# A change to a kernel

A Trainium2 kernel in raw Bass. Each change is traced through the code before it is run; then its result is given, and at the end why.

## The inputs

The reference program's inputs, by name, type and shape:

~~~text
x: float32 [6250, 256]
src: int32 [100000]
dst: int32 [100000]
L0_gnn_W0: float32 [256, 256]
L0_gnn_b0: float32 [256]
L0_gnn_g0: float32 [256]
L0_gnn_beta0: float32 [256]
L0_gnn_W1: float32 [256, 256]
L0_gnn_b1: float32 [256]
L0_gnn_g1: float32 [256]
L0_gnn_beta1: float32 [256]
L0_mix_w_qkv: float32 [768, 256, 5]
L0_mix_bn_gamma: float32 [768]
L0_mix_bn_beta: float32 [768]
L0_mix_w_dw: float32 [768, 1, 5]
L0_mix_w_pw: float32 [768, 32, 1]
L0_mix_w_res: float32 [256, 512, 1]
L0_mix_b_res: float32 [256]
L0_ffn_W_fx: float32 [256, 512]
L0_ffn_b_fx: float32 [512]
L0_ffn_W_x: float32 [256, 512]
L0_ffn_b_x: float32 [512]
L0_ffn_W_slice: float32 [64, 64]
L0_ffn_b_slice: float32 [64]
L0_ffn_W_q: float32 [64, 64]
L0_ffn_W_k: float32 [64, 64]
L0_ffn_W_v: float32 [64, 64]
L0_ffn_W_out: float32 [512, 256]
L0_ffn_b_out: float32 [256]
L0_ffn_temperature: float32 [1, 8, 1, 1]
~~~

## The kernel

This version passes the check below. Parts that the changes do not touch are left out, as marked.

~~~python
import concourse.bass as bass
from concourse import mybir
from contextlib import ExitStack
F32 = mybir.dt.float32
BF16 = mybir.dt.bfloat16
I32 = mybir.dt.int32
U16 = mybir.dt.uint16
ALU = mybir.AluOpType
ACT = mybir.ActivationFunctionType
AX = mybir.AxisListType
N, D = 6250, 256
P = 128
PT, NT = 125, 50
E = 100000
EQ = E // PT
NCK = 8
PADKEY = 480.0
GRP = 8
NGA = 784
NGRP = NGA // GRP
QS = 4
QS_LOG = 2
NSL = 992
NQ = NSL // QS
SUM_BANKS = (3, 4, 5, 7)
SB = len(SUM_BANKS)
IDLE_LOG = 12
IDLE_STEP = 82
assert 0 <= 50 * IDLE_STEP * NQ - NQ * 2 ** IDLE_LOG < 2 ** IDLE_LOG
NSG = NSL // GRP
NPK = 3
ROUND = 16
PACK = 4
RG = 4
UNR = 5
NM = NT // 2
EARLY = (0, 3)
XR = 4
LN_Z, LN_X = 13, 27
SLOTS = 2 * (NM - 1) + 13
TABLE_PARTS = [slice(0, 10), slice(10, 20), slice(20, 30), slice(30, 40), slice(40, 45), slice(45, 50)]
X_PARTS = [slice(5 * k, 5 * k + 5) for k in range(10)]
ROW_PARTS = [slice(0, 10), slice(10, 20), slice(20, 35), slice(35, 50)]
CH3 = 3 * D
NG = 16
H, HD, G = 8, 64, 64
HG = H * G
LN_EPS = 1e-5
MAXN = 0.9999899864196777
ATANH_MAXN = 6.102372169494629
PARTS = (slice(0, 112), slice(112, PT))
def rows_dma(eng, dst, src, sem):
    for p in PARTS:
        eng.dma_start(dst[p], src[p]).then_inc(sem, 16)
GRAM_TILES = dict(zip([(level, back) for level in range(8, 14) for back in range(2)],
                      ((0, 1), (1, 6), (6, 8), (8, 13), (13, 16), (16, 21), (21, 25), (25, 30), (30, 35), (35, 40), (40, 45), (45, 50))))
HIN = 6
NORM_FIRST = 12
NORM_TILES = dict(zip(GRAM_TILES, ((12, 14), (14, 20), (20, 22), (22, 28), (28, 31), (31, 37), (37, 41), (41, 47), (47, 50), (50, 50), (50, 50), (50, 50))))
class Order:
    def __init__(self, eng, sem):
        self.eng, self.sem, self.count = eng, sem, 0
    def link(self, ins):
        ins.then_inc(self.sem, 1)
        self.count += 1
        self.eng.wait_ge(self.sem, self.count)
    def link_all(self, instructions):
        for ins in instructions:
            self.mark(ins)
        self.wait()
    def mark(self, ins):
        ins.then_inc(self.sem, 1)
        self.count += 1
    def wait(self):
        self.eng.wait_ge(self.sem, self.count)
    def turn(self):
        self.eng.sem_clear(self.sem)
        self.count = 0
def run_tiles(eng, order, step, n, lag):
    peel = lag + 2 + (lag % 2)
    for i in range(peel):
        step(i, i % 2)
    with eng.Fori(0, (n - peel) // 2) as j:
        if order:
            order.turn()
        step(j * 2 + peel, 0)
        step(j * 2 + (peel + 1), 1)
    for i in range(n, n + lag):
        step(i, i % 2)
def at_slot(i, k):
    t, odd = divmod(i - k, 2)
    return t if not odd and 0 <= t < NM else None
def parity_count(t, l):
    return t // 2 + 1 + (NM + 1 - t % 2) // 2 * l
def window(step, slot, early):
    rounds = NSL // ROUND
    for i in range(early):
        slot(i)
    for r in range(rounds):
        step(r)
        if early + r < SLOTS:
            slot(early + r)
    for i in range(early + rounds, SLOTS):
        slot(i)
def tile_at(i, lag):
    return i - lag if 0 <= i - lag < NT else None
def slots_of(l):
    return NT + (LN_X + 4 if l == 1 else LN_Z + 1)
def group_due(i, lag):
    g, rest = divmod(i - lag, 10)
    return g if rest == 0 and 0 <= g < NT // 10 else None
def roots_due(i, l):
    first = min(max((i - (LN_Z - 2)) // 10 + 1, 0), NT // 10)
    second = min(max((i - (LN_X - 2)) // 10 + 1, 0), NT // 10) if l == 1 else 0
    return 1 + NT // 10 * l + first + second
def h_bank(a, l):
    return 3 if a % 2 == 0 and (l == 0 or a < 26) else 7
def live(i, lag, n=NT):
    if isinstance(i, int):
        return i - lag if 0 <= i - lag < n else None
    return i - lag
def gps_kernel(nc, a, out):
    ctx = ExitStack()
    with ctx:
        def sb(name, shape, dt=F32):
            return ctx.enter_context(nc.sbuf_tensor(name, shape, dt))
        def sem(name):
            return ctx.enter_context(nc.semaphore(name))
        x_d = a["x"].rearrange("(p t) c -> p t c", t=NT)
        out_d = out.rearrange("(p t) c -> p t c", t=NT)
        table = [nc.dram_tensor(f"table{l}", (N, D), F32, kind="Internal").ap() for l in range(2)]
        table_d = [t.rearrange("(p t) c -> p t c", t=NT) for t in table]
        mix_d = nc.dram_tensor("mix_rows", (N, D), F32, kind="Internal").ap().rearrange("(p t) c -> p t c", t=NT)
        nodes_all = sb("nodes", [P, NT * D])
        nodes = nodes_all[0:PT, :].rearrange("p (t c) -> p t c", c=D)
        big = sb("big", [P, 2 * NT * 257])
# ... lines 137 to 144 left out
        arena_b = sb("arena_b", [P, 16 * 257 + 2 * GRP * PT])
        def carve(arena, at, shape, dt=F32, parts=P):
            n = 1
            for s in shape:
                n *= s
            words = n if dt in (F32, I32) else (n + 1) // 2
            v = arena[0:parts, at:at + words]
            if dt != F32:
                v = v.bitcast(dt)
            if len(shape) == 2:
                v = v.rearrange("p (a b) -> p a b", b=shape[1])
            elif len(shape) == 3:
                v = v.rearrange("p (a b c) -> p a b c", b=shape[1], c=shape[2])
            return v, at + words
# ... lines 159 to 191 left out
        ident = sb("ident", [P, P])
# ... lines 193 to 252 left out
        wqkv_w, o = carve(arena_b, 2 * D + 4 * PT, [2, CH3])
        wqkv_w_flat = arena_b[:, o - 2 * CH3:o]
        wblock_w, o = carve(arena_b, o, [6, P])
        wblock_w_flat = arena_b[:, o - 6 * P:o]
        wres_w, o = carve(arena_b, o, [4, D])
        wres_w_flat = arena_b[:, o - 4 * D:o]
        bres_w, o = carve(arena_b, o, [D], F32, PT)
        qbias_w, o = carve(arena_b, o, [CH3], BF16, 3)
        assert o <= 16 * 257 + 2 * GRP * PT - 2 * D
        ffw = big[0:PT, :].rearrange("p (h t c) -> p t h c", h=2, c=257)[:, :, :, 0:D]
        w_fx, o = carve(arena_a, 0, [2, HG])
        w_out, o = carve(arena_a, o, [H, D], F32, HD)
        wx_stage, o = carve(arena_a, o, [2, HG])
        beta_row = arena_a[0:1, o - 2 * HG:o - HG]
        b_fx, o = carve(arena_a, o, [HG], F32, 1)
        wc, o = carve(arena_b, 2 * D + 4 * PT, [2, HG])
        lrows_at = 2 * D + 4 * PT
        wxT_flat = arena_b[:, o:o + 4 * D]
        wxT, _ = carve(arena_b, o, [4, D])
        xl_ring, o = carve(arena_b, o, [XR, 257], F32, PT)
        xlT_ring, o = carve(arena_b, o, [2, PT])
        ew_ring, o = carve(arena_b, o, [3, HG], F32, PT)
        th_ring, o = carve(arena_b, o, [2, D], F32, PT)
        assert o <= 16 * 257 + 2 * GRP * PT - 2 * D
        lsplit, o = carve(arena_b, lrows_at, [4, HG], F32, 3)
        lsplit_bf, o = carve(arena_b, o, [3, HG], BF16, 3)
        lbrow, o = carve(arena_b, o, [HG], F32, 3)
        bo_row, o = carve(arena_b, o, [D], F32, 3)
        assert o <= 16 * 257 + 2 * GRP * PT - 4 * D
        wT_ring, o = carve(arena_b, 0, [8, PT])
        m_out, _ = carve(arena_b, 16 * 257 + 2 * GRP * PT - 4 * D, [4, D])
        tok, o = carve(arena_b, 0, [4, 257])
        tokT, o = carve(arena_b, o, [2, HG])
        osT = tokT.rearrange("p a b -> p (a b)")[0:HD, :].rearrange("p (h c) -> p h c", c=P)
        stok, o = carve(arena_b, o, [HG], F32, HD)
        attnT = stok
        qT, o = carve(arena_b, o, [HG], F32, HD)
        kT, o = carve(arena_b, o, [HG], F32, HD)
        vv, o = carve(arena_b, o, [HG], F32, HD)
# ... lines 292 to 305 left out
        ps = ctx.enter_context(nc.psum_tensor("ps", [P, 8, 512], F32))
        sems = {}
        def s(name):
            if name not in sems:
                sems[name] = sem(name)
            return sems[name]
# ... lines 312 to 316 left out
        def run_halves(v, width, gap):
            g = v[:, 0:width].rearrange("p (g c) -> p g c", c=2 * gap)
            return g[:, :, 0:gap], g[:, :, gap:2 * gap]
        block = ctx.enter_context(nc.Block())
        @block.sync
        def _(sp):
# ... lines 323 to 352 left out
            def tell_landed(l, grp):
                slot = grp % RG
                per_layer = (NGRP - slot + RG - 1) // RG
                sp.wait_ge(s(f"gathered{slot}"), (grp // RG + 1 + per_layer * l) * (16 * GRP))
                sp.sem_inc(s("landed"), GRP)
# ... lines 358 to 373 left out
                def load_rows(k, l=l):
                    rows_dma(sp, nodes[:, ROW_PARTS[k], :], table_d[l][:, ROW_PARTS[k], :], s(f"rows_back{k}"))
# ... lines 376 to 388 left out
                    def load_mix(k):
                        rows_dma(sp, mixo[:, 10 * k:10 * k + 10, :], mix_d[:, 10 * k:10 * k + 10, :], s(f"mix_back{k}"))
                    def load_x(k):
                        if k >= 5:
                            sp.wait_ge(s(f"nodes_back{k - 5}"), 64)
                        sp.wait_ge(s("u_ready"), NT + X_PARTS[k].stop)
                        rows_dma(sp, nodes[:, X_PARTS[k], :], x_d[:, X_PARTS[k], :], s(f"nodes_back{k % 5}"))
# ... lines 396 to 412 left out
            for k in range(5):
                sp.wait_ge(s("out_ready"), 10 * (k + 1))
                rows_dma(sp, out_d[:, 10 * k:10 * k + 10, :], nodes[:, 10 * k:10 * k + 10, :], s("out_stored"))
            sp.wait_ge(s("out_stored"), 160)
# ... lines 417 to 419 left out
        def _(pool):
# ... lines 421 to 441 left out
            def gather_group(l, grp):
                slot = grp % RG
                if grp >= RG:
                    pool.wait_ge(s("slots_free"), (grp - RG + 1) + (NGRP - RG) * l)
                for k in range(GRP):
                    n = grp * GRP + k
                    pool.indirect_dma_start(
                        gat[:, GRP * slot + k, 0:D], None, table[l],
                        bass.IndirectOffsetOnAxis(ap=s_dst[:, n:n + 1], axis=0)).then_inc(s(f"gathered{slot}"), 16)
# ... lines 451 to 466 left out
            def post_slot(i):
                c = tile_at(i, LN_X + 2)
                if c is not None:
                    pool.wait_ge(s("recip_ready"), c + 1)
                    w = ew_ring[:, c % 3, :].rearrange("p (h g) -> p h g", g=G)
                    pool.tensor_tensor(w, w, head8[:, c % 2, 2, :].unsqueeze(2).to_broadcast([PT, H, G]), ALU.mult).then_inc(s("w_ready"), 1)
                b = tile_at(i, LN_Z)
                if b is not None:
                    for k, ts in enumerate(X_PARTS):
                        if b == ts.start:
                            pool.wait_ge(s(f"nodes_back{k % 5}"), 64 + 32 * (k // 5))
                    pool.wait_ge(s("mix_scaled"), b + 1)
                    pool.tensor_tensor(mixo[:, b, :], mixo[:, b, :], nodes[:, b, :], ALU.add).then_inc(s("base_made"), 1)
                b = tile_at(i, LN_Z + 2)
                if b is not None:
                    pool.wait_ge(s("silu_made"), b + 1)
                    pool.wait_ge(s("base_made"), b + 1)
                    pool.tensor_tensor(nodes[:, b, :], acc[:, b, 0:D], mixo[:, b, :], ALU.add).then_inc(s("x2_made"), 1)
            for i in range(slots_of(1)):
                post_slot(i)
        @block.scalar
        def _(act):
# ... lines 489 to 510 left out
            def normalize(first, stop):
                for t in range(first, stop):
                    act.activation(nodes[:, t, :], nodes[:, t, :], ACT.Identity, bias=lnst[:, t, 1:2], scale=lnst[:, t, 0:1]).then_inc(s("xn_ready"), 1)
            normalize(0, NORM_FIRST)
            act.wait_ge(s("means_summed"), 1)
# ... lines 516 to 556 left out
            for l in range(2):
                def onehots(r, l=l):
                    for grp in (2 * r, 2 * r + 1):
                        made = (grp - RG + 1) * (GRP // QS) + NQ * l
                        if made > 0:
                            act.wait_ge(s("agg_made"), made)
                        for k in range(GRP):
                            ins = act.activation(away[:, k, :], iota_row[:, :], ACT.Abs, bias=s_row[:, grp * GRP + k:grp * GRP + k + 1])
                        ao.link(ins)
                        ao.link(act.activation(onehot[:, GRP * (grp % RG):GRP * (grp % RG + 1), :], away, ACT.Relu, scale=-1.0, bias=ones[:, 0:1]))
                        act.sem_inc(s("onehot_ready"), 1)
                def load_rows(t, l=l):
                    act.dma_start(hin_w[:, t % 2, :], table_d[0][:, NM * l + t, :]).then_inc(s(f"hin_loaded{t % 2}"), 16)
# ... lines 570 to 633 left out
                        ao.link(act.activation(junk[:, 0:CH3], cat[:, t % 3, 0:CH3], ACT.Square, accum_out=c(t, 0)))
                act.wait_ge(s("row_ready"), 1)
                act.wait_ge(s("ring_free"), l + 1)
                act.wait_ge(s(f"table{l}_stored"), 160 if l == 0 else 32 * len(TABLE_PARTS))
                load_rows(0)
                load_rows(1)
                window(onehots, mix_slot, EARLY[l])
                act.sem_inc(s("mix_tiles_done"), 1)
                def post_slot(i, l=l):
                    c = tile_at(i, LN_X + 3) if l == 1 else None
                    if c is not None:
                        act.wait_ge(s("w_ready"), c + 1)
                        act.activation(ffw[:, c, :, :], ew_ring[:, c % 3, :].rearrange("p (a b) -> p a b", a=2), ACT.Copy).then_inc(s("w_kept"), 1)
                    c = tile_at(i, LN_X) if l == 1 else None
                    if c is not None:
                        act.wait_ge(s("xl_turned"), c + 1)
                        if c >= 1:
                            act.wait_ge(s("logits_made"), c)
                        act.activation(xlT_ring, ps[:, 5, 0:2 * PT].rearrange("p (k c) -> p k c", k=2), ACT.Copy).then_inc(s("xlT_ready"), 1)
                    a = tile_at(i, 0)
                    if a is not None:
                        act.wait_ge(s("u_turned"), a + (NT * l + 1))
                        if a >= 2:
                            act.wait_ge(s("h_made"), a + (NT * l - 1))
                        act.activation(uT_ring[:, 2 * (a % 2):2 * (a % 2) + 2, :],
                                       ps[:, 6, 0:D].rearrange("p (k c) -> p k c", k=2)[:, :, 0:PT], ACT.Copy).then_inc(s("uT_ready"), 1)
                    b = tile_at(i, LN_Z - 1) if l == 1 else None
                    if b is not None:
                        if b == 0:
                            act.wait_ge(s("nf_ready"), 1)
                        if b % 10 == 0:
                            act.wait_ge(s(f"mix_back{b // 10}"), 32)
                        act.activation(mixo[:, b, :], mixo[:, b, :], ACT.Copy, scale=nf2[:, b:b + 1]).then_inc(s("mix_scaled"), 1)
                    c = tile_at(i, LN_X + 1) if l == 1 else None
                    if c is not None:
                        act.wait_ge(s("shifted"), c + 1)
                        act.activation(ew_ring[:, c % 3, :], ew_ring[:, c % 3, :], ACT.Exp).then_inc(s("exp_done"), 1)
                    b = tile_at(i, LN_Z)
                    if b is not None:
                        act.wait_ge(s("z_ready"), b + (NT * l + 1))
                        if l == 0:
                            act.activation(nodes[:, b, :], acc[:, b, 0:D], ACT.Silu).then_inc(s("silu_done"), 1)
                        else:
                            if b >= 2:
                                act.wait_ge(s("silu_made"), b - 1)
                            act.activation(th_ring[:, b % 2, :], acc[:, b, 0:D], ACT.Tanh).then_inc(s("tanh_done"), 1)
                    a = tile_at(i, 1)
                    if a is not None:
                        act.wait_ge(s("h_made"), a + (NT * l + 1))
                        act.activation(acc[:, a, 0:D], ps[0:PT, h_bank(a, l), 0:D], ACT.Copy).then_inc(s("h_kept"), 1)
                    if l == 1 and i == 1:
                        act.wait_ge(s("norm2_ready"), 2)
                        ao.link(act.activation(mean[:, :], fac[:, :], ACT.Sqrt))
                        act.activation(nf2[:, :], mean[:, :], ACT.Tanh).then_inc(s("ftanh_ready"), 1)
                    if l == 1 and i == 3:
                        act.wait_ge(s("bx_turned"), 1)
                        act.activation(b_x8T[:, :], ps[0:HD, 4, 0:H], ACT.Copy).then_inc(s("bxT_ready"), 1)
                    if l == 1 and i == 15:
                        for k in range(2):
                            act.wait_ge(s("wx_turned"), k + 1)
                            act.activation(wxT_flat[:, k * 512:(k + 1) * 512], ps[:, k, :], ACT.Copy).then_inc(s("wxT_ready"), 1)
                    for lag in (LN_Z - 2, LN_X - 2)[0:l + 1]:
                        g = group_due(i, lag)
                        if g is not None:
                            act.wait_ge(s("var_ready"), roots_due(i, l))
                            act.activation(cols[:, 1, 10 * g:10 * g + 10], cols[:, 0, 10 * g:10 * g + 10], ACT.Sqrt).then_inc(s("std_ready"), 1)
# ... lines 700 to 711 left out
            act.wait_ge(s("tail_made"), 5)
            act.activation(attnT, ps[0:HD, 5, :], ACT.Copy).then_inc(s("tail_kept"), 1)
            act.wait_ge(s("tail_made"), 6)
            act.wait_ge(s("osT_zeroed"), 1)
            for hh in range(2):
                act.activation(osT[:, hh:H:2, hh * HD:(hh + 1) * HD],
                               ps[0:HD, 6, :].rearrange("p (h c) -> p h c", c=HD)[:, hh:H:2, :], ACT.Copy).then_inc(s("tail_kept"), 1)
            act.wait_ge(s("tail_made"), 7)
            act.activation(m_out, ps[:, 0:4, 0:D], ACT.Copy).then_inc(s("tail_kept"), 1)
            for t in range(NT):
                act.wait_ge(s("w_turned"), t + 1)
                if t >= 2:
                    act.wait_ge(s("y_made"), t - 1)
                act.activation(wT_ring[:, 4 * (t % 2):4 * (t % 2) + 4, :], ps[:, t % 2, 0:4 * PT].rearrange("p (k c) -> p k c", k=4), ACT.Copy).then_inc(s("wT_ready"), 1)
        @block.tensor
        def _(pe):
            pe.wait_ge(s("consts_set"), 1)
            pe.wait_ge(s("gw_loaded"), 64)
            for l in range(2):
                for k in range(2):
                    for b in range(2):
                        mm = pe.transpose(ps[:, 4 + l, k * D + b * P:k * D + (b + 1) * P],
                                          wstage[:, l, b, k * P:(k + 1) * P], ident[:, :])
                mm.then_inc(s("gw_turned"), 1)
            pe.wait_ge(s("wq_loaded"), 16)
            pe.wait_ge(s("small_loaded"), 6 * 16)
            for n in range(12):
                k, j = divmod(n, 6)
                taps = wq_stage[:, j, :].rearrange("p (c f) -> p c f", f=5)
                mm = pe.transpose(ps[:, n // 4, n % 4 * P:(n % 4 + 1) * P], taps[:, k * P:(k + 1) * P, 2], ident[:, :])
                if n % 4 == 3:
                    mm.then_inc(s("mw_turned"), 1)
# ... lines 744 to 757 left out
            def gram_tiles(level, back):
                for t in range(*GRAM_TILES[level, back]):
                    pe.wait_ge(s("centred"), t + 1)
                    for k in range(2):
                        mm = pe.matmul(ps[:, 6 + k, 0:257], hin[:, t % HIN, k * P:(k + 1) * P], hin[:, t % HIN, :],
                                       start=(t == 0), stop=(t == NT - 1))
                    mm.then_inc(s("centred_used"), 1)
# ... lines 765 to 782 left out
            def normal_sums():
                pe.wait_ge(s("prods_ready"), 1)
                for w in range(2):
                    for n in range(2):
                        for k in range(2):
                            mm = pe.matmul(ps[:, 4 + 2 * w + n, 0:CH3 // 2], ones[:, :], prod[:, 2 * w + k, n * CH3 // 2:(n + 1) * CH3 // 2],
                                           start=(k == 0), stop=(k == 1))
                mm.then_inc(s("bnsums_made"), 1)
# ... lines 791 to 851 left out
            for l in range(2):
# ... lines 853 to 871 left out
                def mix_slot(i, l=l):
# ... lines 873 to 889 left out
                    if t is not None:
                        pe.wait_ge(s("o_ready"), g(t) + 1)
                        if g(t) >= 1:
                            pe.wait_ge(s("oT_ready"), g(t))
                        pe.wait_ge(s("rT_ready"), 2 * min(g(t) + 3, NM * (l + 1)))
                        for j in range(4):
                            mm = pe.transpose(ps[:, 2, j * PT:(j + 1) * PT], o_ring[:, t % 2, j * P:(j + 1) * P], ident[0:PT, 0:PT])
# ... lines 897 to 931 left out
                    if t is not None:
                        if t >= 3:
                            pe.wait_ge(s("oT_ready"), g(t) - 2)
                        for j in range(4):
                            mm = pe.transpose(ps[:, 2, j * PT:(j + 1) * PT], cat[:, t % 3, j * P:(j + 1) * P], ident[0:PT, 0:PT])
                        mm.then_inc(s("r_turned"), 1)
                window(products, mix_slot, EARLY[l])
                pe.wait_ge(s("gw_ready"), 4)
                pe.wait_ge(s("gbias_ready"), 2)
                def post_slot(i, l=l):
                    c = tile_at(i, LN_X + 1) if l == 1 else None
                    if c is not None:
                        if c == 0:
                            pe.wait_ge(s("wc_ready"), 2)
                        pe.wait_ge(s("xlT_ready"), c + 1)
                        if c >= 1:
                            pe.wait_ge(s("shifted"), c)
                        pe.matmul(ps[0:PT, 4, :], ones3[:, 0:PT], lbias3[:, :], start=True, stop=False)
                        for k in range(2):
                            mm = pe.matmul(ps[0:PT, 4, :], xlT_ring[:, k, :], wc[:, k, :], start=False, stop=(k == 1))
                        mm.then_inc(s("logits_made"), 1)
                    c = tile_at(i, LN_X) if l == 1 else None
                    if c is not None:
                        pe.wait_ge(s("xl_ready"), c + 1)
                        if c >= 1:
                            pe.wait_ge(s("xlT_ready"), c)
                        for k in range(2):
                            mm = pe.transpose(ps[:, 5, k * PT:(k + 1) * PT], xl_ring[:, c % XR, k * P:(k + 1) * P], ident[0:PT, 0:PT])
                        mm.then_inc(s("xl_turned"), 1)
                    a = tile_at(i, 0)
                    if a is not None:
                        pe.wait_ge(s("u_ready"), a + (NT * l + 1))
                        if a >= 1:
                            pe.wait_ge(s("uT_ready"), a + NT * l)
                        for k in range(2):
                            mm = pe.transpose(ps[:, 6, k * P:k * P + PT], u_ring[:, a % 2, k * P:(k + 1) * P], ident[0:PT, 0:PT])
                        mm.then_inc(s("u_turned"), 1)
                    c = tile_at(i, LN_X + 3) if l == 1 else None
                    if c is not None:
                        pe.wait_ge(s("w_ready"), c + 1)
                        for j in range(4):
                            mm = pe.matmul(ps[:, j, 0:257], ew_ring[:, c % 3, j * P:(j + 1) * P], xl_ring[:, c % XR, :], start=(c == 0), stop=(c == NT - 1))
                        mm.then_inc(s("w_used"), 1)
                    a = tile_at(i, 1)
                    if a is not None:
                        pe.wait_ge(s("uT_ready"), a + (NT * l + 1))
                        at = ps[0:PT, h_bank(a, l), 0:D]
                        if a >= 2:
                            pe.wait_ge(s("h_kept"), a + NT * l - (1 if h_bank(a - 1, l) != h_bank(a, l) else 0))
                        pe.matmul(at, ones3[:, 0:PT], gbias3[l][:, :], start=True, stop=False)
                        for k in range(2):
                            mm = pe.matmul(at, uT_ring[:, 2 * (a % 2) + k, :], wT[l][:, k, :], start=False, stop=(k == 1))
                        mm.then_inc(s("h_made"), 1)
                    if l == 1 and i == 2:
                        pe.wait_ge(s("ffn_loaded"), 8 * 16)
                        pe.transpose(ps[0:HD, 4, 0:H], b_x8[:, :], ident[0:H, 0:H]).then_inc(s("bx_turned"), 1)
                    if l == 1 and i == 4:
                        pe.wait_ge(s("bxT_ready"), 1)
                        for h in range(H):
                            mm = pe.matmul(ps[0:3, 5, h * G:(h + 1) * G], b_x8T[:, h:h + 1].to_broadcast([HD, 3]), w_small[0:HD, 0, :], start=True, stop=True)
                        mm.then_inc(s("lb_made"), 1)
                    if l == 1 and i == 14:
                        pe.wait_ge(s("first_ffn_loaded"), 32)
                        for n in range(8):
                            j, k = divmod(n, 2)
                            mm = pe.transpose(ps[:, n // 4, n % 4 * P:(n % 4 + 1) * P], wx_stage[:, k, j * P:(j + 1) * P], ident[:, :])
                            if n % 4 == 3:
                                mm.then_inc(s("wx_turned"), 1)
# ... lines 1000 to 1007 left out
                for i in range(slots_of(l)):
                    post_slot(i)
            pe.wait_ge(s("w_used"), NT)
            pe.sem_inc(s("slices_summed"), 1)
            pe.wait_ge(s("tok_ready"), 1)
# ... lines 1013 to 1039 left out
            for h in range(H):
                hs = slice(h * HD, (h + 1) * HD)
                mm = pe.transpose(ps[0:HD, 5, hs], attn[:, hs], ident[0:HD, 0:HD])
            mm.then_inc(s("tail_made"), 1)
            pe.wait_ge(s("tail_kept"), 7)
            for h in range(H):
                hs = slice(h * HD, (h + 1) * HD)
                mm = pe.matmul(ps[0:HD, 6, hs], vv[:, hs], attnT[:, hs], start=True, stop=True)
            mm.then_inc(s("tail_made"), 1)
            pe.wait_ge(s("tail_kept"), 9)
            for h in range(H):
                mm = pe.matmul(ps[:, h // 2, 0:D], osT[:, h, :], w_out[:, h, :], start=(h % 2 == 0), stop=(h % 2 == 1))
                if h == 0:
                    pe.matmul(ps[0:HD, 0, 0:D], ones3[:, 0:HD], gbias3[0][:, :], start=False, stop=False)
            mm.then_inc(s("tail_made"), 1)
            pe.wait_ge(s("tail_kept"), 10)
            for i in range(NT + 1):
                t = tile_at(i, 0)
                if t is not None:
                    if t >= 2:
                        pe.wait_ge(s("wT_ready"), t - 1)
                    for j in range(4):
                        mm = pe.transpose(ps[:, t % 2, j * PT:(j + 1) * PT], ffw[:, t, j // 2, j % 2 * P:(j % 2 + 1) * P], ident[0:PT, 0:PT])
                    mm.then_inc(s("w_turned"), 1)
                t = tile_at(i, 1)
                if t is not None:
                    pe.wait_ge(s("wT_ready"), t + 1)
                    if t >= 2:
                        pe.wait_ge(s("out_ready"), t - 1)
                    for j in range(4):
                        mm = pe.matmul(ps[0:PT, 4 + t % 2, 0:D], wT_ring[:, 4 * (t % 2) + j, :], m_out[:, j, :], start=(j == 0), stop=(j == 3))
                    mm.then_inc(s("y_made"), 1)
        @block.vector
        def _(dve):
            do = Order(dve, s("dve_order"))
            link = do.link
            bit_i = bins_i[:, 0, 0:NCK]
            dve.wait_ge(s("consts_set"), 1)
            for j in range(7):
                link(dve.tensor_scalar(bins_i[:, 1, j:j + 1], lane[:, :], j, 1, ALU.arith_shift_right, ALU.bitwise_and))
            link(dve.tensor_scalar(sign[:, :], bins_i[:, 1, 0:7], 2.0, -1.0, ALU.mult, ALU.add))
# ... lines 1081 to 1096 left out
            def exchange(lo, up, out_lo, out_up):
                do.mark(dve.tensor_tensor(out_lo, lo, up, ALU.min))
                do.mark(dve.tensor_tensor(out_up, lo, up, ALU.max))
                do.wait()
# ... lines 1101 to 1113 left out
            def split3(dst, src, n, split=split, split_bf=split_bf):
                part = [split_bf[:, k, 0:n] for k in range(3)]
                link(dve.tensor_copy(part[0], src))
                link(dve.tensor_tensor(split[:, 0, 0:n], src, part[0], ALU.subtract))
                link(dve.tensor_copy(part[1], split[:, 0, 0:n]))
                link(dve.tensor_tensor(split[:, 1, 0:n], split[:, 0, 0:n], part[1], ALU.subtract))
                link(dve.tensor_copy(part[2], split[:, 1, 0:n]))
                link(dve.tensor_scalar(split[:, 2, 0:n], part[0], ident[0:3, 0:1], None, ALU.mult))
                link(dve.scalar_tensor_tensor(out=split[:, 3, 0:n], in0=part[1], scalar=ident[0:3, 1:2], in1=split[:, 2, 0:n], op0=ALU.mult, op1=ALU.add))
                link(dve.scalar_tensor_tensor(out=dst, in0=part[2], scalar=ident[0:3, 2:3], in1=split[:, 3, 0:n], op0=ALU.mult, op1=ALU.add))
            def mean_var(ts=slice(0, NT)):
                mean_e, m2_e, mean_o, m2_o = (lnst[:, ts, k] for k in (1, 2, 4, 5))
                d0, d1, d2, d3 = (cols[:, k, ts] for k in range(4))
                link(dve.tensor_tensor(d0, mean_e, mean_o, ALU.add))
                link(dve.tensor_tensor(d1, mean_e, mean_o, ALU.subtract))
                link(dve.tensor_scalar(mean[:, ts], d0, 0.5, None, ALU.mult))
                link(dve.tensor_tensor(d3, m2_e, m2_o, ALU.add))
                link(dve.scalar_tensor_tensor(out=d0, in0=d1, scalar=0.25, in1=d1, op0=ALU.mult, op1=ALU.mult))
                link(dve.scalar_tensor_tensor(out=d1, in0=d3, scalar=1.0 / D, in1=d0, op0=ALU.mult, op1=ALU.add))
                dve.tensor_scalar(d0, d1, LN_EPS, None, ALU.add).then_inc(s("var_ready"), 1)
# ... lines 1134 to 1145 left out
            link(dve.scalar_tensor_tensor(out=c2, in0=c0, scalar=-LN_EPS, in1=c3, op0=ALU.add, op1=ALU.mult))
            dve.tensor_scalar(c0, c2, float(D), 1e-30, ALU.mult, ALU.max).then_inc(s("norm2_ready"), 1)
            dve.wait_ge(s("consts_set"), 1)
            dve.wait_ge(s("gw_loaded"), 64)
            def bias_rows():
                for l in range(2):
                    split3(gbias3[l][:, :], brow[:, l, :], D)
                    dve.engine_nop().then_inc(s("gbias_ready"), 1)
# ... lines 1154 to 1179 left out
            dve.wait_ge(s("xn_ready"), 1)
            dve.tensor_scalar(hin[:, 0, 0:D], nodes[:, 0, :], fac[:, 0:1], None, ALU.mult).then_inc(s("scaled"), 1)
            halves = lambda ap: ap.rearrange("p (a b) -> p a b", a=2)
            def centre_tiles(level, back):
                for t in range(*GRAM_TILES[level, back]):
                    if t == 0:
                        dve.wait_ge(s("mu_ready"), 1)
                    dve.wait_ge(s("xn_ready"), t + 1)
                    if t >= HIN:
                        dve.wait_ge(s("centred_used"), t - HIN + 1)
                    dve.scalar_tensor_tensor(out=hin[:, t % HIN, 0:D], in0=nodes[:, t, :], scalar=fac[:, t:t + 1],
                                             in1=mu[0:PT, :], op0=ALU.mult, op1=ALU.subtract).then_inc(s("centred"), 1)
            def centre_sums():
                dve.wait_ge(s("muT_ready"), 1)
                dve.wait_ge(s("off_ready"), 1)
                link(dve.tensor_tensor(muT, muT, offT, ALU.add))
                dve.wait_ge(s("off_turned"), 2)
                dve.wait_ge(s("cov_ready"), 1)
                dve.tensor_tensor(cov, cov, ps[:, 4:6, 0:D], ALU.subtract).then_inc(s("cov_ready"), 1)
                for k in range(2):
                    link(dve.tensor_scalar(prod[:, 2 + k, :], wqkv[:, k, :], muT[:, k:k + 1], None, ALU.mult))
            def weigh_sums():
                dve.wait_ge(s("cw_made"), 1)
                for k in range(2):
                    link(dve.tensor_tensor(halves(prod[:, k, :]), ps[:, 4 + 2 * k:6 + 2 * k, 0:CH3 // 2], halves(wqkv[:, k, :]), ALU.mult))
                dve.sem_inc(s("prods_ready"), 1)
            def take_sums():
                dve.wait_ge(s("bnsums_made"), 1)
                link(dve.tensor_scalar(halves(prod[:, 2, :]), ps[:, 6:8, 0:CH3 // 2], 1.0, None, ALU.mult))
                dve.tensor_scalar(halves(prod[:, 0, :]), ps[:, 4:6, 0:CH3 // 2], LN_EPS, None, ALU.add).then_inc(s("bnvar_ready"), 1)
            def invert(half):
                dve.wait_ge(s("bnstd_ready"), 1)
                c = slice(half * CH3 // 2, (half + 1) * CH3 // 2)
                link(dve.reciprocal(prod[:, 3, c], prod[:, 1, c]))
            def scales():
                link(dve.tensor_tensor(prod[:, 3, :], prod[:, 3, :], bn_gam, ALU.mult))
                link(dve.tensor_tensor(prod[:, 2, :], prod[:, 2, :], prod[:, 3, :], ALU.mult))
            def scaled_weights():
                link(dve.tensor_tensor(prod[:, 2, :], bn_bet, prod[:, 2, :], ALU.subtract))
                for k in range(2):
                    link(dve.tensor_tensor(wqkv[:, k, :], wqkv[:, k, :], prod[:, 3, :], ALU.mult))
                split3(qbias3, prod[0:3, 2, :], CH3)
                dve.sem_inc(s("mixw_ready"), 1)
# ... lines 1223 to 1235 left out
            for level in range(8, 18):
# ... lines 1237 to 1264 left out
                if level == 15:
                    dve.wait_ge(s("totals_made"), 1)
                    T = slice(1, NT + 1)
# ... lines 1268 to 1371 left out
            for l in range(2):
# ... lines 1373 to 1396 left out
                def mix_slot(i, l=l):
# ... lines 1398 to 1406 left out
                    if before is not None:
                        dve.wait_ge(s("on2_ready"), g(before) + 1)
                        dve.tensor_scalar(c(before, 15), c(before, 3), 1e-30, None, ALU.max).then_inc(s("on2_clipped"), 1)
                        link(dve.tensor_tensor(c(before, 4), c(before, 12), c(before, 12), ALU.mult))
                    nxt = at_slot(i, 0)
# ... lines 1412 to 1463 left out
                def post_slot(i, l=l):
                    c = tile_at(i, LN_X) if l == 1 else None
                    if c is not None:
                        if c >= XR:
                            dve.wait_ge(s("w_used"), c - XR + 1)
                        dve.tensor_scalar(xl_ring[:, c % XR, 0:D], nodes[:, c, :], mean[:, c:c + 1], cols[:, 2, c:c + 1],
                                          ALU.subtract, ALU.mult).then_inc(s("xl_ready"), 1)
                    a = tile_at(i, 0)
                    if a is not None:
                        if a >= 2:
                            dve.wait_ge(s("u_turned"), a + (NT * l - 1))
                        for k, ts in enumerate(ROW_PARTS):
                            if a == ts.start:
                                dve.wait_ge(s(f"rows_back{k}"), 32 * (l + 1))
                        dve.scalar_tensor_tensor(out=u_ring[:, a % 2, :], in0=acc[:, a, 0:D], scalar=cols[:, 2, a:a + 1], in1=nodes[:, a, :],
                                                 op0=ALU.mult, op1=ALU.add).then_inc(s("u_ready"), 1)
                    c = tile_at(i, LN_X + 1) if l == 1 else None
                    if c is not None:
                        dve.wait_ge(s("logits_made"), c + 1)
                        link(dve.tensor_reduce(head8[:, c % 2, 0, :], heads(ps[0:PT, 4, :]), AX.X, ALU.max))
                        if c >= 3:
                            dve.wait_ge(s("w_used"), c - 2)
                            dve.wait_ge(s("w_kept"), c - 2)
                        dve.tensor_tensor(heads(ew_ring[:, c % 3, :]), heads(ps[0:PT, 4, :]), head8[:, c % 2, 0, :].unsqueeze(2).to_broadcast([PT, H, G]),
                                          ALU.subtract).then_inc(s("shifted"), 1)
                    for lag in (LN_Z - 1, LN_X - 1)[0:l + 1]:
                        g = group_due(i, lag)
                        if g is not None:
                            dve.wait_ge(s("std_ready"), roots_due(i - 1, l))
                            link(dve.reciprocal(cols[:, 2, 10 * g:10 * g + 10], cols[:, 1, 10 * g:10 * g + 10]))
                    b = tile_at(i, LN_Z)
                    if b is not None:
                        ht = acc[:, b, 0:D]
                        link(dve.scalar_tensor_tensor(out=ht, in0=ht, scalar=mean[:, b:b + 1], in1=gam, op0=ALU.subtract, op1=ALU.mult))
                        dve.scalar_tensor_tensor(out=ht, in0=ht, scalar=cols[:, 2, b:b + 1], in1=bet, op0=ALU.mult, op1=ALU.add).then_inc(s("z_ready"), 1)
                    c = tile_at(i, LN_X + 2) if l == 1 else None
                    if c is not None:
                        dve.wait_ge(s("exp_done"), c + 1)
                        link(dve.tensor_reduce(head8[:, c % 2, 1, :], heads(ew_ring[:, c % 3, :]), AX.X, ALU.add))
                        if c >= 2:
                            dve.wait_ge(s("w_ready"), c - 1)
                        dve.reciprocal(head8[:, c % 2, 2, :], head8[:, c % 2, 1, :]).then_inc(s("recip_ready"), 1)
                    b = tile_at(i, LN_Z + 1) if l == 1 else None
                    if b is not None:
                        dve.wait_ge(s("tanh_done"), b + 1)
# ... lines 1509 to 1523 left out
                    if l == 1 and i == 0:
                        dve.wait_ge(s("mix_tiles_done"), 2)
                        dve.tensor_scalar(fac[:, :], nf2[:, :], 1e-30, None, ALU.max).then_inc(s("norm2_ready"), 1)
                    if l == 1 and i == 3:
                        dve.wait_ge(s("ftanh_ready"), 1)
# ... lines 1529 to 1564 left out
            dve.wait_ge(s("slices_summed"), 1)
            dve.wait_ge(s("w_kept"), NT)
            link(dve.tensor_scalar(rb[:, 0, :], ps[:, 0:4, D:D + 1].rearrange("p a b -> p (a b)"), 1e-5, None, ALU.add))
            link(dve.reciprocal(rb[:, 1, :], rb[:, 0, :]))
# ... lines 1569 to 1574 left out
            mx = head8[0:HD, 0, 0, :]
            link(dve.tensor_reduce(mx, heads(ps[0:HD, 4, :]), AX.X, ALU.max))
            dve.tensor_tensor(heads(attn), heads(ps[0:HD, 4, :]), mx.unsqueeze(2).to_broadcast([HD, H, G]), ALU.subtract).then_inc(s("shifted"), 1)
            dve.wait_ge(s("exp_done"), NT + 1)
            link(dve.tensor_reduce(head8[0:HD, 0, 1, :], heads(attn), AX.X, ALU.add))
            link(dve.reciprocal(head8[0:HD, 0, 2, :], head8[0:HD, 0, 1, :]))
            dve.tensor_tensor(heads(attn), heads(attn), head8[0:HD, 0, 2, :].unsqueeze(2).to_broadcast([HD, H, G]), ALU.mult).then_inc(s("attn_ready"), 1)
            for t in range(NT):
                dve.wait_ge(s("y_made"), t + 1)
                dve.tensor_tensor(nodes[:, t, :], ps[0:PT, 4 + t % 2, 0:D], nodes[:, t, :], ALU.add).then_inc(s("out_ready"), 1)
def kernel(**inputs):
    import numpy as _np
    import concourse.bacc as _bacc
    from concourse import mybir as _mybir
    from concourse.bass_utils import run_bass_kernel_spmd as _run
    nc = _bacc.Bacc("TRN2", target_bir_lowering=False, num_devices=1)
    arrays, args = {}, {}
    for name, value in inputs.items():
        value = _np.ascontiguousarray(value)
        arrays[f"in_{name}_dram"] = value
        args[name] = nc.dram_tensor(f"in_{name}_dram", value.shape, _mybir.dt.from_np(value.dtype), kind="ExternalInput").ap()
    out = nc.dram_tensor("out_0_dram", (N, D), _mybir.dt.float32, kind="ExternalOutput").ap()
    gps_kernel(nc, args, out)
    r = _run(nc, [arrays], core_ids=[0])
    return r.results[0]["out_0_dram"]
~~~

## The check

Each version is built for the chip and then run in the instruction-level simulator with its race detector on. The run must end, and the outputs must be finite and agree with the reference within bounds. A version can fail by a data race, a semaphore race, a deadlock, NaN or inf, wrong values, a read of memory that it has not written, or a refusal by the build. The simulator fills memory that was never written with NaN and refuses most reads of bytes that still belong to an earlier tile.

## Change 1, to the kernel above

~~~diff
--- before.py
+++ after.py
@@ -105,7 +105,7 @@
 def tile_at(i, lag):
     return i - lag if 0 <= i - lag < NT else None
 def slots_of(l):
-    return NT + (LN_X + 4 if l == 1 else LN_Z + 1)
+    return NT + (LN_X + 5 if l == 1 else LN_Z + 1)
 def group_due(i, lag):
     g, rest = divmod(i - lag, 10)
     return g if rest == 0 and 0 <= g < NT // 10 else None
@@ -259,7 +259,7 @@
         bres_w, o = carve(arena_b, o, [D], F32, PT)
         qbias_w, o = carve(arena_b, o, [CH3], BF16, 3)
         assert o <= 16 * 257 + 2 * GRP * PT - 2 * D
-        ffw = big[0:PT, :].rearrange("p (h t c) -> p t h c", h=2, c=257)[:, :, :, 0:D]
+        turned_w = big[:, :].rearrange("p (h t c) -> p t h c", h=2, c=257)[:, :, :, 0:2 * PT]
         w_fx, o = carve(arena_a, 0, [2, HG])
         w_out, o = carve(arena_a, o, [H, D], F32, HD)
         wx_stage, o = carve(arena_a, o, [2, HG])
@@ -279,7 +279,6 @@
         lbrow, o = carve(arena_b, o, [HG], F32, 3)
         bo_row, o = carve(arena_b, o, [D], F32, 3)
         assert o <= 16 * 257 + 2 * GRP * PT - 4 * D
-        wT_ring, o = carve(arena_b, 0, [8, PT])
         m_out, _ = carve(arena_b, 16 * 257 + 2 * GRP * PT - 4 * D, [4, D])
         tok, o = carve(arena_b, 0, [4, 257])
         tokT, o = carve(arena_b, o, [2, HG])
@@ -640,10 +639,10 @@
                 window(onehots, mix_slot, EARLY[l])
                 act.sem_inc(s("mix_tiles_done"), 1)
                 def post_slot(i, l=l):
-                    c = tile_at(i, LN_X + 3) if l == 1 else None
+                    c = tile_at(i, LN_X + 4) if l == 1 else None
                     if c is not None:
-                        act.wait_ge(s("w_ready"), c + 1)
-                        act.activation(ffw[:, c, :, :], ew_ring[:, c % 3, :].rearrange("p (a b) -> p a b", a=2), ACT.Copy).then_inc(s("w_kept"), 1)
+                        act.wait_ge(s("w_turned"), c + 1)
+                        act.activation(turned_w[:, c, :, :], ps[:, 5:7, D:D + 2 * PT], ACT.Copy).then_inc(s("w_kept"), 1)
                     c = tile_at(i, LN_X) if l == 1 else None
                     if c is not None:
                         act.wait_ge(s("xl_turned"), c + 1)
@@ -718,11 +717,6 @@
                                ps[0:HD, 6, :].rearrange("p (h c) -> p h c", c=HD)[:, hh:H:2, :], ACT.Copy).then_inc(s("tail_kept"), 1)
             act.wait_ge(s("tail_made"), 7)
             act.activation(m_out, ps[:, 0:4, 0:D], ACT.Copy).then_inc(s("tail_kept"), 1)
-            for t in range(NT):
-                act.wait_ge(s("w_turned"), t + 1)
-                if t >= 2:
-                    act.wait_ge(s("y_made"), t - 1)
-                act.activation(wT_ring[:, 4 * (t % 2):4 * (t % 2) + 4, :], ps[:, t % 2, 0:4 * PT].rearrange("p (k c) -> p k c", k=4), ACT.Copy).then_inc(s("wT_ready"), 1)
         @block.tensor
         def _(pe):
             pe.wait_ge(s("consts_set"), 1)
@@ -972,6 +966,11 @@
                         for j in range(4):
                             mm = pe.matmul(ps[:, j, 0:257], ew_ring[:, c % 3, j * P:(j + 1) * P], xl_ring[:, c % XR, :], start=(c == 0), stop=(c == NT - 1))
                         mm.then_inc(s("w_used"), 1)
+                        if c >= 1:
+                            pe.wait_ge(s("w_kept"), c)
+                        for j in range(4):
+                            mm = pe.transpose(ps[:, 5 + j // 2, D + j % 2 * PT:D + (j % 2 + 1) * PT], ew_ring[:, c % 3, j * P:(j + 1) * P], ident[0:PT, 0:PT])
+                        mm.then_inc(s("w_turned"), 1)
                     a = tile_at(i, 1)
                     if a is not None:
                         pe.wait_ge(s("uT_ready"), a + (NT * l + 1))
@@ -1053,22 +1052,12 @@
                     pe.matmul(ps[0:HD, 0, 0:D], ones3[:, 0:HD], gbias3[0][:, :], start=False, stop=False)
             mm.then_inc(s("tail_made"), 1)
             pe.wait_ge(s("tail_kept"), 10)
-            for i in range(NT + 1):
-                t = tile_at(i, 0)
-                if t is not None:
-                    if t >= 2:
-                        pe.wait_ge(s("wT_ready"), t - 1)
-                    for j in range(4):
-                        mm = pe.transpose(ps[:, t % 2, j * PT:(j + 1) * PT], ffw[:, t, j // 2, j % 2 * P:(j % 2 + 1) * P], ident[0:PT, 0:PT])
-                    mm.then_inc(s("w_turned"), 1)
-                t = tile_at(i, 1)
-                if t is not None:
-                    pe.wait_ge(s("wT_ready"), t + 1)
-                    if t >= 2:
-                        pe.wait_ge(s("out_ready"), t - 1)
-                    for j in range(4):
-                        mm = pe.matmul(ps[0:PT, 4 + t % 2, 0:D], wT_ring[:, 4 * (t % 2) + j, :], m_out[:, j, :], start=(j == 0), stop=(j == 3))
-                    mm.then_inc(s("y_made"), 1)
+            for t in range(NT):
+                if t >= 4:
+                    pe.wait_ge(s("out_ready"), t - 3)
+                for j in range(4):
+                    mm = pe.matmul(ps[0:PT, 4 + t % 4, 0:D], turned_w[:, t, j // 2, j % 2 * PT:(j % 2 + 1) * PT], m_out[:, j, :], start=(j == 0), stop=(j == 3))
+                mm.then_inc(s("y_made"), 1)
         @block.vector
         def _(dve):
             do = Order(dve, s("dve_order"))
@@ -1483,7 +1472,7 @@
                         link(dve.tensor_reduce(head8[:, c % 2, 0, :], heads(ps[0:PT, 4, :]), AX.X, ALU.max))
                         if c >= 3:
                             dve.wait_ge(s("w_used"), c - 2)
-                            dve.wait_ge(s("w_kept"), c - 2)
+                            dve.wait_ge(s("w_turned"), c - 2)
                         dve.tensor_tensor(heads(ew_ring[:, c % 3, :]), heads(ps[0:PT, 4, :]), head8[:, c % 2, 0, :].unsqueeze(2).to_broadcast([PT, H, G]),
                                           ALU.subtract).then_inc(s("shifted"), 1)
                     for lag in (LN_Z - 1, LN_X - 1)[0:l + 1]:
@@ -1581,7 +1570,7 @@
             dve.tensor_tensor(heads(attn), heads(attn), head8[0:HD, 0, 2, :].unsqueeze(2).to_broadcast([HD, H, G]), ALU.mult).then_inc(s("attn_ready"), 1)
             for t in range(NT):
                 dve.wait_ge(s("y_made"), t + 1)
-                dve.tensor_tensor(nodes[:, t, :], ps[0:PT, 4 + t % 2, 0:D], nodes[:, t, :], ALU.add).then_inc(s("out_ready"), 1)
+                dve.tensor_tensor(nodes[:, t, :], ps[0:PT, 4 + t % 4, 0:D], nodes[:, t, :], ALU.add).then_inc(s("out_ready"), 1)
 def kernel(**inputs):
     import numpy as _np
     import concourse.bacc as _bacc
~~~

### Trace

1. Hunks in order.
- `slots_of(1)`: 81 becomes 82.
- `ffw` (125 partitions of `big`) becomes `turned_w` (128 partitions, columns 0:250 of each 257-wide row).
- `wT_ring` is removed.
- ACT: the copy of `ew_ring` at lag 30 becomes a copy of `ps[:, 5:7, 256:506]` at lag 31. It waits on `w_turned` and increments `w_kept`.
- ACT: the tail loop that filled `wT_ring` goes, with its waits on `w_turned` and `y_made` and its `wT_ready` increments.
- PE: after the slice sums at lag 30, four transposes into banks 5 and 6 from column 256, a wait on `w_kept`, and a `w_turned` increment.
- PE: the tail transposes go. The output products read `turned_w` and rotate over banks 4 to 7.
- DVE: `ew_ring` reuse waits on `w_turned` instead of `w_kept`, and the last adds use bank `4 + t % 4`.

2. Slot count. At lag `LN_X + 4` = 31, tile 49 falls in slot 80, and `range(82)` reaches slot 81. ACT makes 50 increments of `w_kept`, so DVE's `dve.wait_ge(s("w_kept"), NT)` is met.

3. Layout. `ew_ring[:, c % 3, j*P:(j+1)*P]` is [125,128], and its transpose is [128,125]. For j = 0..3 it goes to bank 5,5,6,6 at columns 256,381,256,381. The last column written is 505, inside 512. The copy has shape [128,2,250] on both sides. The final product reads half `j // 2`, column `j % 2 * PT`, so every block lands where it is read: K = 128, M = 125, N = 256. A PE read from SBUF and a ScalarE fp32 read from PSUM are both legal.

4. Does `turned_w` overwrite live `acc` or `mixo`? Their layout definition is left out. The printed readers of tile c finish at Pool's `x2_made`, slot c+15. Pool's `w_ready` for c comes at slot c+29, and PE waits `w_ready >= c+1` before the slice sums and the transposes, so `w_turned` and the copy follow. Pool is not strictly ordered across its cores by program order, but x2 of tile c is also upstream by value: DVE's centred tile is made from `nodes[:, c, :]`, though its statistics waits are partly unseen. No printed line contradicts the order. Whether partitions 125:128 of `big` hold anything else cannot be seen.

5. `ew_ring` reuse. At c = 3 DVE waits `w_used >= 1` and `w_turned >= 1`, so both PE readers of slot 0 are finished. ACT no longer reads the ring there, so dropping `w_kept` from that wait is sound.

6. Can the new waits deadlock? Take slot 40.
- PE needs `w_kept >= 10` before transposing tile 10. ACT supplies it at the head of its slot 40, from tile 9, which PE turned in slot 39.
- ACT in slot 39 needs `h_made` for a = 38. PE makes it in slot 39 after its own `w_kept >= 9`, given at the head of ACT's slot 39.
- DVE in slot 40 (c = 12) needs `w_turned >= 10`, supplied by PE in slot 39.

No cycle is found. At c = 0 there is no wait. In the last slots the u and h work is gone, which only removes waits.

7. Banks 5 and 6 have other users in the same slots. PE writes `ps[:, 5, k * PT:(k + 1) * PT]` for xl and `ps[:, 6, k * P:k * P + PT]` for u. ACT reads those back for `xlT_ring` and `uT_ring`. The bytes do not overlap: columns 0:253 against 256:506. The Trainium skill on PSUM says that two engines on one bank and quadrant at the same time raise `PSUM_COLLISION`, even at disjoint columns. Ordering is therefore needed per bank, not per byte.

8. Is the new PE write ordered against ACT's xl copy? PE's slot 40 runs:
- logits c = 12;
- xl transposes c = 13 into bank 5, then `xl_turned`;
- u transposes a = 40 into bank 6, then `u_turned`;
- slice sums c = 10, then `pe.wait_ge(s("w_kept"), c)` with 10, then w transposes into banks 5 and 6.

ACT's slot 40 runs:
- copy of w tile 9, giving `w_kept` = 10;
- wait `xl_turned >= 14` and `logits_made >= 13`, then the read of bank 5 columns 0:250;
- wait `u_turned`, then the read of bank 6.

PE's wait on `w_kept` is met by the instruction just before the xl copy. Nothing in PE's path to its w transposes waits for `xlT_ready >= 14` or for `uT_ready` of a = 40. Those waits come later: `uT_ready` for a = 40 at the h product in slot 41, and `xlT_ready >= 14` at the next logits. The remaining wait, `w_ready >= 11`, rests on `exp_done` of tile 10 from ACT's slot 38. ACT may therefore read bank 5 or 6 while PE writes it.

9. The first trip is wider still. In slot 30, c = 0 has no `w_kept` wait. After the sums PE writes banks 5 and 6 while ACT may be copying xl tile 3 or u tile 30 from them.

10. The reverse direction, slot 40: ACT's w copy of tile 9 reads both banks. PE's xl transposes of tile 13 into bank 5 wait only `xl_ready` and `xlT_ready >= 13`, the latter given in ACT's slot 39. The u transposes wait `uT_ready` for a = 39, also from slot 39. Neither follows `w_kept >= 10`, which comes after both in PE's stream. This pair is unordered too.

11. Did the former code share banks in this way? The printed post-slot pairs keep a bank to one handoff:
- bank 4 by `logits_made`/`shifted`;
- bank 5 by `xl_turned`/`xlT_ready`;
- bank 6 by `u_turned`/`uT_ready`;
- banks 3 and 7 by `h_made`/`h_kept`, with `h_bank` leaving bank 3 at a = 26.

In the post slots from 30 on, the change is what first puts two independent handoffs into banks 5 and 6.

12. Accumulation. A `first_mm` clears bits across its bank. Banks 5 and 6 hold only transposes in these slots, so no partial sum is lost. The slice sums stay in banks 0 to 3 and h is in bank 7. Values at byte level stay right.

13. Tail. For t < 4 the output products take banks 4 to 7 without `out_ready`. `tail_kept >= 10` follows ACT's reads of 5 and 6 and, through attention, DVE's reads of 4. Bank 7's last h copy precedes these on ACT. From t = 4, `out_ready >= t - 3` frees the bank. `m_out` is no longer near a `wT_ring`, and `turned_w` is complete because DVE waited on `w_kept >= NT` before the tail.

14. Weighing. Shapes, slot counts, ring reuse, tail order and progress all close. The open fault is banks 5 and 6: PE writes against ACT reads with no semaphore between them, first at slot 30 and then in most slots. The columns are disjoint, so a byte-only check would not see it. A bank-level check would, and the timing makes overlap likely because ACT's copy and PE's transposes are released close together. The forecast is a bank conflict, reported as a data race. The remaining doubt is whether the overlap is counted by bank.

Verdict before the run: it fails with a data race (chance of passing: 30 in 100).

### Result

The version failed with a data race.

~~~text
PsumBankConflict: PSUM bank conflict (core 0): Activation READ(ps) and the earlier PE WRITE(ps) both use PSUM bank 5, partitions 0-31, and nothing orders them: the earlier instruction is PE instruction #4177 and engine Activation is only synchronized with PE instructions through #4169.
Prior Instruction I-41176 :  PE Matmult out=[dt.float32@ps_set+2941:[[4096, 128], [1, 125]]] in=[dt.float32@ident_set:[[128, 125], [1, 125]], dt.float32@arena_b_set+3442:[[6112, 125], [1, 128]]] start_tensor_calc=True stop_tensor_calc=True is_transpose=True tile_size=(128, 128) tile_position=(0, 0) 
Current Instruction I-12774 : ACT Activation wait:S[logits_made]>=3 out=[dt.float32@arena_b_set+3064:[[6112, 128], [1, 250]]] in=[dt.float32@ps_set+2560:[[4096, 128], [1, 250]], 0, 1, 0] func=ActivationFunctionType.Copy  update:S[xlT_ready]++1
~~~

## Trying a fix

Step 9 found this fault. Offset 2941 is bank 5, column 381: the second w transpose of tile 0, PE #4177 in slot 30. ACT's read at 2560, with `logits_made` at 3, copies xl tile 3. Steps 8 and 10 give the later slots and the reverse pair.

~~~diff
--- before.py
+++ after.py
@@ -948,4 +948,6 @@
                     if c is not None:
                         pe.wait_ge(s("xl_ready"), c + 1)
+                        if c >= 4:
+                            pe.wait_ge(s("w_kept"), c - 3)
                         if c >= 1:
                             pe.wait_ge(s("xlT_ready"), c)
@@ -969,4 +971,6 @@
                         if c >= 1:
                             pe.wait_ge(s("w_kept"), c)
+                        pe.wait_ge(s("xlT_ready"), min(c + 4, NT))
+                        pe.wait_ge(s("uT_ready"), NT + min(c + LN_X + 4, NT))
                         for j in range(4):
                             mm = pe.transpose(ps[:, 5 + j // 2, D + j % 2 * PT:D + (j % 2 + 1) * PT], ew_ring[:, c % 3, j * P:(j + 1) * P], ident[0:PT, 0:PT])
~~~

The w transposes now follow ACT's xl and u copies of their slot, and the next xl and u transposes follow the w copy. ACT reaches those copies with PE work already issued, so no cycle is seen; both `min` calls stop at the last increments, 50 and 100. The u transposes need no wait of their own, since xl precedes them in every slot from 31 to 49. Left-out users of these banks or of `big` remain the risk. Chance of passing: 86 in 100.

The patched version passed the check.

The run confirms that the two hunks together clear the check; neither was tested alone, and the patched version was not run on a chip. The patch cures the fault: the waits order both directions in banks 5 and 6 and keep the early transposes. It gives up overlap: PE's w transposes, and the h product queued behind them, follow ACT's xl and u copies of the slot.

## Why change 1 failed

The rule that decides the case, from the Trainium skill's page on PSUM and from the message, is that TensorE and ScalarE must be ordered per bank and 32-partition quadrant, even at disjoint columns.

In the earlier kernel's printed lines bank 5 had only the xl handoff at this point, guarded by `xlT_ready`; w was turned in the tail.

By that page a chip is harmed whenever the accesses overlap in time: `PSUM_COLLISION` and wrong read data, disjoint columns included (not run here).

The trace in hindsight. Step 9 named the reported pair as one of two: slot 30, w tile 0, with xl tile 3 or u tile 30. Steps 7 and 8 gave the bank rule and the missing order.

Step 11 is false in "keep a bank to one handoff": bank 4 also carries `bx_turned`/`bxT_ready` at i == 2, and bank 5 carries `lb_made` at i == 4, both before the first xl slot, 27. Its conclusion for slots from 30 on stands.

The result settles step 14's doubt: the checker counts by bank. Step 10's reverse pair was not the one reported; the patched version orders it with `w_kept` before the xl transposes (failure not run on its own). Step 4 leaned on unseen lines about `big`, and step 13 on the left-out tail. Step 13's remark that `m_out` is "no longer near a `wT_ring`" is wrong: `wT_ring` ended at word 1000 of `arena_b` and `m_out` begins at word 5088, so the two were never near.

To carry over. When a second PE-to-ACT handoff is placed in a PSUM bank that already carries one, check that semaphores order each PE write of one handoff against each ACT read of the other, whichever comes first, wherever the two share a 32-partition quadrant. The first trip is included, and disjoint columns are no excuse.
